# A change to a kernel

A Trainium2 kernel in Tile for eight cores. Each change is traced through the code before it is run; then its result is given, and at the end why.

## The inputs

From the reference program:

~~~python
kernel_name = 'mk_adj_resnorm_d2_adj_r2_eb3365'
~~~

The reference program's inputs, by name, type and shape, before any split over the cores:

~~~text
x: bfloat16 [3072, 128]
adj: bfloat16 [3072, 3072]
L0_gnn_w_h: bfloat16 [384, 128]
L0_gnn_w_hf: bfloat16 [256, 128]
L0_gnn_wq: bfloat16 [2, 128, 128]
L0_gnn_wk: bfloat16 [2, 128, 128]
L0_gnn_wv: bfloat16 [2, 128, 128]
L0_gnn_ffn_w: bfloat16 [2, 128, 128]
L0_gnn_ffn_b: bfloat16 [2, 128]
L1_gnn_W0: bfloat16 [3, 128, 128]
L1_gnn_b0: bfloat16 [128]
L1_gnn_W1: bfloat16 [3, 128, 128]
L1_gnn_b1: bfloat16 [128]
~~~

## The kernel

This version passes the check below.

~~~python
import concourse.bass as bass
from concourse import mybir
from concourse.masks import make_identity
BF = mybir.dt.bfloat16
F32 = mybir.dt.float32
ACT = mybir.ActivationFunctionType
ALU = mybir.AluOpType
R, T, P = 8, 3, 128
GROUPS = [list(range(8))]
ORDER = [(0, 0), (0, 1), (1, 0), (1, 1), (0, 2), (1, 2), (2, 0), (2, 1), (2, 2)]
ORDERED = {mybir.EngineType.PE, mybir.EngineType.Activation, mybir.EngineType.DVE, mybir.EngineType.Pool}
def input_shard_spec():
    return {"adj": (("core_a", "core_b", "hbm"), None)}
def kernel(tc, ins, outs):
    nc = tc.nc
    out = outs[0]
    with (
        tc.sbuf_pool(name="const", bufs=1) as cp,
        tc.sbuf_pool(name="work", bufs=2) as wp,
        tc.psum_pool(name="psum", bufs=2) as pp,
        tc.tile_pool(name="dram", bufs=1, space=bass.MemoryType.DRAM) as dp,
    ):
        Body(tc, nc, ins, out, cp, wp, pp, dp).run()
class Body:
    def __init__(self, tc, nc, ins, out, cp, wp, pp, dp):
        self.tc, self.nc, self.ins, self.out = tc, nc, ins, out
        self.cp, self.wp, self.pp, self.dp = cp, wp, pp, dp
    def c(self, shape, dt, name):
        return self.cp.tile(shape, dt, name=name, tag=name)
    def w(self, shape, dt, name, bufs=2):
        return self.wp.tile(shape, dt, name=name, tag=name, bufs=bufs)
    def bank(self, k, shape, dt, name):
        self.nps = getattr(self, "nps", 0) + 1
        return self.pp.tile(shape, dt, name=f"{name}_{self.nps}", tag=f"ps{self.nps}", bufs=1, offset=2048 * k)
    def big(self, shape, dt, name):
        self.kb = (getattr(self, "kb", -1) + 1) % len(self.slots)
        return self.bank(2 * self.slots[self.kb], shape, dt, name)
    def rot(self, shape, dt, name):
        self.kr = (getattr(self, "kr", -1) + 1) % len(self.rots)
        return self.bank(self.rots[self.kr], shape, dt, name)
    def att_ps(self, shape, dt, name):
        return self.bank(6, shape, dt, name)
    def misc(self, shape, dt, name="misc"):
        self.kmm = (getattr(self, "kmm", -1) + 1) % len(self.miscs)
        return self.bank(self.miscs[self.kmm], shape, dt, name)
    def m1(self, shape, dt, name):
        if self.late:
            self.km = 13 - getattr(self, "km", 6)
            return self.bank(self.km, shape, dt, name)
        return self.misc(shape, dt, name)
    def warm(self, n, rhs, lhs=None):
        ps = self.att_ps([P, 512], F32, "warm")
        for _ in range(n):
            self.nc.tensor.matmul(ps[:, :rhs.shape[-1]], rhs[:, :P] if lhs is None else lhs, rhs, start=True, stop=True)
    def load(self):
        nc, ins = self.nc, self.ins
        self.A = [self.c([P, 3072], BF, f"A{c}") for c in range(T)]
        adj = ins["adj"][:, :].rearrange("(p t) j -> p t j", t=T)
        self.xall = self.c([P, R, T, P], BF, "xall")
        x = ins["x"][:, :].rearrange("(r p t) f -> p r (t f)", r=R, t=T)
        xv = self.xall[:].rearrange("p r t f -> p r (t f)")
        sy, ac = nc.sync, nc.scalar
        for h, q in enumerate((sy, ac)):
            q.dma_start(out=xv[:, h * 4:(h + 1) * 4], in_=x[:, h * 4:(h + 1) * 4])
        self.wh = self.c([P, 3, P], BF, "wh")
        ac.dma_start(out=self.wh[:], in_=ins["L0_gnn_w_h"][:, :].rearrange("(i p) f -> p i f", p=P))
        self.whf = self.c([P, 2, P], BF, "whf")
        ac.dma_start(out=self.whf[:], in_=ins["L0_gnn_w_hf"][:, :].rearrange("(i p) f -> p i f", p=P))
        for h in range(2):
            sy.dma_start(out=self.A[0][:, h * 1536:(h + 1) * 1536], in_=adj[:, 0, h * 1536:(h + 1) * 1536])
        self.nat = {}
        sy.dma_start(out=self.A[1][:], in_=adj[:, 1, :])
        for n in ("wk", "wv", "wq", "ffn_w"):
            self.nat[n] = self.c([P, 2, P], BF, "nat_" + n)
            if n == "ffn_w":
                sy.dma_start(out=self.A[2][:], in_=adj[:, 2, :])
            sy.dma_start(out=self.nat[n][:], in_=ins["L0_gnn_" + n][:, :, :].rearrange("b o f -> o b f"))
        self.fb = self.c([1, 2, P], BF, "fb")
        sy.dma_start(out=self.fb[:], in_=ins["L0_gnn_ffn_b"][:, :].rearrange("(o b) f -> o b f", o=1))
        self.W = {}
        for l in range(2):
            self.W[l] = self.c([P, 3, P], BF, f"W{l}")
            sy.dma_start(out=self.W[l][:], in_=ins[f"L1_gnn_W{l}"][:, :, :].rearrange("k f o -> f k o"))
        self.bb = self.c([1, P], BF, "bb")
        sy.dma_start(out=self.bb[:], in_=ins["L1_gnn_b0"][:].rearrange("(o f) -> o f", o=1))
        sy.dma_start(out=self.b1[0:1, :], in_=ins["L1_gnn_b1"][:].rearrange("(o f) -> o f", o=1))
    def consts(self):
        nc = self.nc
        self.idb = self.c([P, P], BF, "idb")
        self.idf = self.c([P, P], F32, "idf")
        make_identity(nc, self.idb[:])
        make_identity(nc, self.idf[:])
        self.wz = self.c([P, P], BF, "wz")
        nc.vector.memset(self.wz[:], 0.5)
        self.mhalf = self.c([P, 1], F32, "mhalf")
        nc.vector.memset(self.mhalf[:], -0.5)
        self.mone = self.c([P, 1], F32, "mone")
        nc.vector.memset(self.mone[:], -1.0)
        self.xe = self.c([P, P + 1], F32, "xe")
        nc.vector.memset(self.xe[:, P:], (1e-6 * P) ** 0.5)
        self.ones = self.c([2, P], BF, "ones")
        nc.vector.memset(self.ones[:], 1.0)
        iot = self.c([P, 24], mybir.dt.int32, "iot")
        nc.gpsimd.iota(iot[:], pattern=[[1, 24]], base=0, channel_multiplier=0)
        self.iota = self.c([P, 24], F32, "iota")
        nc.gpsimd.tensor_copy(self.iota[:], iot[:])
        self.st = [self.c([P, 9], F32, f"st{i}") for i in range(2 * T)]
        for st in self.st:
            nc.gpsimd.memset(st[:, 6:8], 0.0)
            nc.gpsimd.memset(st[:, 8:9], 1e-5 * P)
        warm = self.c([P, 1], F32, "warmt")
        nc.scalar.activation(warm[:], self.mhalf[:], ACT.Tanh)
        self.warm(26, self.wz[:])
        pid = nc.scalar.partition_id()
        self.xl = self.c([P, T * P], BF, "xl")
        nc.scalar.copy(
            self.xl[:], self.xall[:].rearrange("p r t f -> p r (t f)")[:, bass.ds(pid, 1), :].rearrange("p o f -> p (o f)")
        )
    def setup(self):
        nc = self.nc
        V, S, PE = nc.vector, nc.scalar, nc.tensor
        G = self.att_ps([P, 512], F32, "G")
        for i in range(24):
            s = self.xall[:, i // 3, i % 3, :]
            PE.matmul(G[:, :P], s, s, start=(i == 0), stop=(i == 23))
        Gf = self.c([P, P], F32, "Gf")
        V.tensor_copy(Gf[:], G[:, :P])
        ps = self.rot([P, 3, P], BF, "xlps")
        for c in range(T):
            PE.transpose(ps[:, c, :], self.xl[:, c * P:(c + 1) * P], self.idb[:])
        xlT = self.c([P, 3, P], BF, "xlT")
        xlTf = self.c([P, 3, P], F32, "xlTf")
        S.copy(xlTf[:], ps[:])
        self.adj_quarter(0, 0)
        self.adj_quarter(0, 1)
        gx = self.rot([P, T * P], F32, "Gx")
        for c in range(T):
            PE.matmul(gx[:, c * P:(c + 1) * P], xlTf[:, c, :], Gf[:], start=True, stop=True)
        cn2 = self.c([P, T], F32, "cn2")
        rcn = self.c([P, T], F32, "rcn")
        for c in range(T):
            junk = self.w([P, P], F32, "junk")
            V.tensor_tensor_reduce(junk[:], gx[:, c * P:(c + 1) * P], self.xl[:, c * P:(c + 1) * P], 1.0, 0.0, ALU.mult, ALU.add, cn2[:, c:c + 1])
        nc.gpsimd.tensor_tensor(rcn[:], cn2[:], self.mhalf[:].to_broadcast([P, T]), ALU.pow)
        S.copy(xlT[:], ps[:])
        self.adj_quarter(0, 2)
        self.adj_quarter(0, 3)
        wps = self.rot([P, 4, P], BF, "wtps")
        for i, src in enumerate((self.whf[:, 0, :], self.whf[:, 1, :], self.wh[:, 1, :], self.wh[:, 2, :])):
            PE.transpose(wps[:, i, :], src, self.idb[:])
        wt = self.c([P, 4, P], BF, "wt")
        V.tensor_copy(wt[:], wps[:])
        self.xlT, self.wt = xlT, wt
        self.gxs = self.c([P, T, P], F32, "gxs")
        for c in range(T):
            S.mul(self.gxs[:, c, :], gx[:, c * P:(c + 1) * P], rcn[:, c:c + 1])
    def attw(self, b):
        nc, V = self.nc, self.nc.vector
        ps = self.rot([P, 3, P], BF, f"wt_{b}")
        for i, n in enumerate(("wk", "wv", "wq")):
            nc.tensor.transpose(ps[:, i, :], self.nat[n][:, b, :], self.idb[:])
        wqd = self.c([P, 2, 2, 64], BF, f"wqd{b}")
        wkd = self.c([P, 2, 2, 64], BF, f"wkd{b}")
        wv = self.c([P, P], BF, f"wv{b}")
        hd = [ps[:, i, :].rearrange("p (h d) -> p h d", h=2) for i in (0, 2)]
        for d in range(2):
            V.tensor_copy(wkd[:, :, d, :], hd[0])
        V.tensor_copy(wv[:], ps[:, 1, :])
        for d in range(2):
            V.tensor_copy(wqd[:, :, d, :], hd[1])
        self.wqd.append(wqd)
        self.wkd.append(wkd)
        self.wv.append(wv)
    def ffw(self):
        ps = self.rot([P, 2, P], BF, "ffps")
        for b in range(2):
            self.nc.tensor.transpose(ps[:, b, :], self.nat["ffn_w"][:, b, :], self.idb[:])
        ff = self.c([P, 2, P], F32, "ff")
        self.nc.vector.tensor_copy(ff[:], ps[:])
        self.ffT = [ff[:, b, :] for b in range(2)]
        yield
        ps = self.rot([P, 2], F32, "bbps")
        self.nc.tensor.matmul(ps[:, 0:1], self.bb[:], self.ones[0:1, 0:1], start=True, stop=True)
        self.nc.tensor.matmul(ps[:, 1:2], self.fb[:, 0, :], self.ones[0:1, 0:1], start=True, stop=True)
        self.b0T = self.c([P, 1], F32, "b0T")
        self.nc.vector.tensor_copy(self.b0T[:], ps[:, 0:1])
        self.nfb = self.c([P, 1], F32, "nfb")
        self.nc.vector.tensor_scalar(self.nfb[:], ps[:, 1:2], -1.0, None, ALU.mult)
        yield
        ps = self.rot([P, P], F32, "fbps")
        self.nc.tensor.matmul(ps[:], self.ones[0:1, :], self.fb[:, 1, :], start=True, stop=True)
        self.fbb = self.c([P, P], F32, "fbb")
        self.nfbb = self.c([P, P], F32, "nfbb")
        self.nc.vector.tensor_copy(self.fbb[:], ps[:])
        self.nc.vector.tensor_scalar(self.nfbb[:], ps[:], -1.0, None, ALU.mult)
        yield
        ctr = self.c([P, P], BF, "ctr")
        self.nc.gpsimd.tensor_scalar(ctr[:], self.idb[:], -1.0 / P, None, ALU.add)
        ps = self.rot([P, P], F32, "W2cps")
        self.nc.tensor.matmul(ps[:], ctr[:], self.W2x[0][:], start=True, stop=True)
        self.W2c = self.c([P, P], BF, "W2c")
        self.nc.vector.tensor_copy(self.W2c[:], ps[:])
        yield
    def adj_quarter(self, c, u):
        nc = self.nc
        A = self.A[c][:].rearrange("q (r p t) -> q r t p", r=R, t=T)
        if u == 0:
            self.adjT.append(self.c([P, R, T, P], BF, f"adjT{c}"))
        ps = self.rot([P, 2 * T, P], BF, "adjps")
        for i in range(2):
            for t in range(T):
                nc.tensor.transpose(ps[:, i * T + t, :], A[:, u * 2 + i, t, :], self.idb[:])
        dst = self.adjT[c][:, u * 2:u * 2 + 2, :, :].rearrange("p r t n -> p (r t) n")
        (nc.vector.tensor_copy if u % 2 and (c, u) != (2, 3) else nc.scalar.copy)(dst, ps[:])
    def y_part(self, c, hook=None):
        nc, PE = self.nc, self.nc.tensor
        Y = self.rot([P, P], F32, "Yps")
        for i in range(24):
            if i == 12 and hook:
                hook()
            if c == 0 and i == 12:
                Wps = self.rot([P, 2 * P], F32, "Wps")
                PE.matmul(Wps[:], self.wh[:, 0, :], self.wt[:, 0:2, :].rearrange("p a b -> p (a b)"), start=True, stop=True)
                self.Wf = self.c([P, 2 * P], F32, "Wf")
                nc.vector.tensor_copy(self.Wf[:], Wps[:])
            PE.matmul(Y[:], self.xall[:, i // T, i % T, :], self.adjT[c][:, i // T, i % T, :], start=(i == 0), stop=False)
        PE.matmul(Y[:], self.gxs[:, c, :], self.idf[:], start=False, stop=True)
        Yf = self.w([P, P], F32, "Yf")
        nc.vector.tensor_copy(Yf[:], Y[:])
        self.Yf[c] = Yf
    def f_part(self, c):
        nc, PE, V = self.nc, self.nc.tensor, self.nc.vector
        f0 = self.rot([P, P], F32, "f0")[:]
        PE.matmul(f0, self.wt[:, 2, :], self.xlT[:, c, :], start=True, stop=False)
        PE.matmul(f0, self.Wf[:, :P], self.Yf[c][:], start=False, stop=True)
        r0 = self.w([P, P], F32, "r0")
        V.tensor_scalar(r0[:], f0, 0.0, None, ALU.max)
        f12 = self.rot([P, 2, P], F32, "f12")
        f1, f2 = f12[:, 0, :], f12[:, 1, :]
        PE.matmul(f2, self.wt[:, 3, :], self.xlT[:, c, :], start=True, stop=True)
        PE.matmul(f1, self.Wf[:, P:], self.Yf[c][:], start=True, stop=True)
        t1 = self.w([P, P], F32, "t1")
        V.tensor_tensor(t1[:], r0[:], f1, ALU.mult)
        xh = self.w([P, P], BF, "xTh", bufs=3)
        V.tensor_tensor(xh[:], t1[:], f2, ALU.add)
        xT = self.c([P, P], F32, f"x0_{c}")
        V.tensor_tensor(xT[:], t1[:], f2, ALU.add)
        self.xT[c], self.xh[c] = xT, xh
    def send(self, dst, src, sem, pat):
        self.nsend += 1
        self.cc.remote_dma_broadcast_einops(dst, src, remote_sem=sem, repeat=pat, local_sem=self.s_loc)
        self.sent.append(src)
    def prepare(self, b, c):
        nc, V = self.nc, self.nc.vector
        xh = self.xh[c]
        kk = self.misc([P, 3 * P], F32, "kk")
        for h in range(2):
            nc.tensor.matmul(kk[:, h * P:(h + 1) * P], self.wkd[b][:, h, :, :].rearrange("p a d -> p (a d)"), xh[:], start=True, stop=True)
        nc.tensor.matmul(kk[:, 2 * P:], xh[:], self.wv[b][:], start=True, stop=True)
        kv = self.c([P, 3 * P], BF, f"kv{b}{c}")
        V.tensor_copy(kv[:], kk[:])
        self.send(self.KV[b][c][:], kv[:, :2 * P], self.s_kv[b][c], "R p f -> S p R f")
        self.cc.wait_inc(self.s_kv[b][c], 16, acquire=[self.KV[b][c][:]])
        self.send(self.VV[b][c][:], kv[:, 2 * P:], self.s_vv[b][c], "R p f -> S p R f")
        self.cc.wait_inc(self.s_vv[b][c], 16, acquire=[self.VV[b][c][:]])
        xlo = self.w([P, P], BF, "xTl")
        V.tensor_tensor(xlo[:], self.xT[c][:], xh[:], ALU.subtract)
        yield
        qps = self.misc([P, 2 * P], F32, "qps")
        for h in range(2):
            w = self.wqd[b][:, h, :, :].rearrange("p a d -> p (a d)")
            nc.tensor.matmul(qps[:, h * P:(h + 1) * P], w, xh[:], start=True, stop=False)
            nc.tensor.matmul(qps[:, h * P:(h + 1) * P], w, xlo[:], start=False, stop=True)
        QQ = self.c([P, 2 * P], BF, f"QQ{b}{c}")
        V.tensor_copy(QQ[:], qps[:])
        V.tensor_tensor(QQ[64:, :], qps[64:, :], QQ[64:, :], ALU.subtract)
        self.QQ[b, c] = QQ
        yield
    def epilogue(self, b, c, att):
        nc, V = self.nc, self.nc.vector
        last = (b, c) == (1, T - 1)
        cp = nc.scalar.copy if last else V.tensor_copy
        af = self.w([P, P], F32, "af")
        cp(af[:], att)
        if b == 0:
            xpb = self.w([P, P], F32, "xpb")
            V.tensor_scalar(xpb[:], self.xT[c][:], self.nfb[:], None, ALU.subtract)
        yield 2 if b else 3
        ps = self.m1([P, P], F32, "aT")
        nc.tensor.transpose(ps[:], af[:], self.idf[:])
        aT = self.w([P, P], F32, "aTs")
        cp(aT[:], ps[:])
        yield 1 if b else 2
        z = self.m1([P, P], F32, "z")
        if b == 0:
            nc.tensor.matmul(z[:], self.ffT[b], aT[:], start=True, stop=True)
            xh = self.w([P, P], BF, "xTh", bufs=3)
            V.scalar_tensor_tensor(xh[:], z[:], self.nfb[:], xpb[:], ALU.max, ALU.add)
            xT = self.c([P, P], F32, f"x1_{c}")
            V.scalar_tensor_tensor(xT[:], z[:], self.nfb[:], xpb[:], ALU.max, ALU.add)
            self.xT[c], self.xh[c] = xT, xh
            yield 2
            for _ in self.prepare(1, c):
                yield 2
            xp = self.m1([P, P], F32, "xn1ps")
            nc.tensor.transpose(xp[:], xT[:], self.idf[:])
            xn = self.c([P, P], F32, f"xn1_{c}")
            if c < T - 1:
                V.tensor_tensor(xn[:], xp[:], self.fbb[:], ALU.add)
            else:
                V.tensor_copy(xn[:], xp[:])
            self.xN[c] = xn
            return
        x = self.xe[:, :P] if last else self.c([P, P], F32, f"x2_{c}")
        zm = self.w([P, P], F32, "zm")
        junk = self.w([P, P], F32, "junk")
        fl2 = self.w([P, 1], F32, "fl2")
        rfl = self.w([P, 1], F32, "rfl")
        xb = self.c([P, P], BF, f"xb{c}")
        xn = self.w([P, P], F32, "xn")
        xs = self.c([P, 2 * P], BF, f"xns{c}")
        if last:
            nc.tensor.matmul(z[:], self.ones[0:1, :], self.fb[:, b, :], start=True, stop=False)
            nc.tensor.matmul(z[:], aT[:], self.ffT[b], start=False, stop=True)
            nc.scalar.activation(zm[:], z[:], ACT.Relu)
            nc.gpsimd.tensor_tensor(x[:], zm[:], self.xN[c][:], ALU.add)
            nc.scalar.activation(self.w([P, P + 1], F32, "junke")[:], self.xe[:], ACT.Square, accum_out=fl2[:])
            nc.gpsimd.tensor_tensor(rfl[:], fl2[:], self.mhalf[:], ALU.pow)
            yield 1
            nc.scalar.mul(xn[:], x[:], rfl[:])
        else:
            nc.tensor.matmul(z[:], aT[:], self.ffT[b], start=True, stop=True)
            V.tensor_tensor(zm[:], z[:], self.nfbb[:], ALU.max)
            V.tensor_tensor(x[:], zm[:], self.xN[c][:], ALU.add)
            V.tensor_tensor_reduce(junk[:], x[:], x[:], 1.0, 1e-6 * P, ALU.mult, ALU.add, fl2[:])
            nc.gpsimd.tensor_tensor(rfl[:], fl2[:], self.mhalf[:], ALU.pow)
            yield 3
            V.tensor_scalar(xn[:], x[:], rfl[:], None, ALU.mult)
        nc.gpsimd.tensor_copy(xb[:], x[:])
        yield 1 + c
        ps = self.m1([P, P], F32, "xnT")
        nc.tensor.transpose(ps[:], xn[:], self.idf[:])
        cp(xs[:, :P], ps[:])
        hi, lo = (x[:] for x in self.XN[c])
        self.send(hi, xs[:, :P], self.s_xn[c][0], "R p f -> S p R f")
        if c:
            self.cc.wait_inc(self.s_xn[c][0], 16, acquire=[hi])
        V.tensor_tensor(xs[:, P:], ps[:], xs[:, :P], ALU.subtract)
        self.xns[c] = xs
        self.send(lo, xs[:, P:], self.s_xn[c][1], "R p f -> S p R f")
        if c:
            self.cc.wait_inc(self.s_xn[c][1], 16, acquire=[lo])
        else:
            self.cc.wait_inc(self.s_xn[c][1], 32, acquire=[hi, lo])
        self.send(self.XD[c * R * P:(c + 1) * R * P, :].rearrange("(r p) f -> r p f", r=R), xb[:], self.s_xd, "R p f -> S R p f")
        if last:
            self.cc.wait_inc(self.s_xd, 48, acquire=[self.XD[:, :]])
    def advance(self, g):
        d = next(g, None)
        if d is None:
            self.side.remove(g)
        else:
            self.due[g] = self.half + d
    def halfstep(self):
        self.half += 1
        for g in list(self.side):
            if self.due[g] <= self.half:
                self.advance(g)
    def score(self, un):
        nc = self.nc
        b, c, t, u = un
        sc = self.big([P, 4, 2, P], F32, "sc")
        for i in range(4):
            for h in range(2):
                nc.tensor.matmul(sc[:, i, h, :], self.KV[b][t][:, u * 4 + i, h * P:(h + 1) * P], self.QQ[b, c][:, h * P:(h + 1) * P], start=True, stop=True)
        S = self.w([P, 4, 2, P], BF, "S", bufs=4)
        nc.scalar.activation(S[:], sc[:], ACT.Tanh)
        return S
    def av(self, un, S):
        nc = self.nc
        b, c, t, u = un
        if (b, c) not in self.att:
            self.att[b, c] = self.bank(5 + (b + c) % 2, [P, P], F32, "att")
            self.seen[b, c] = 0
        att = self.att[b, c]
        for i in range(4):
            for h in range(2):
                k = self.seen[b, c]
                self.seen[b, c] += 1
                nc.tensor.matmul(
                    att[:, h * 64:(h + 1) * 64], S[:, i, h, :],
                    self.VV[b][t][:, u * 4 + i, h * 64:(h + 1) * 64],
                    start=(k == 0), stop=(k == 47), skip_group_check=True,
                )
        if self.seen[b, c] == 48:
            g = self.epilogue(b, c, att[:])
            self.side.append(g)
            self.advance(g)
    def unit(self):
        un = self.units.pop(0)
        self.pend.append((un, self.score(un)))
        self.halfstep()
        if len(self.pend) > 2:
            self.av(*self.pend.pop(0))
        self.halfstep()
    def fill(self, n, data, k=3):
        ps = self.bank(k, [P, 512], F32, "fill")
        for _ in range(n):
            self.nc.tensor.matmul(ps[:], self.idb[:], data[:, :512], start=True, stop=True)
    def attention(self):
        while self.units:
            self.unit()
    def cos(self):
        nc, V = self.nc, self.nc.vector
        self.slots = [0, 1, 2]
        self.cand = [self.c([P, T, 8], F32, f"cand{c}") for c in range(T)]
        self.ci = [self.c([P, T, 8], mybir.dt.uint32, f"ci{c}") for c in range(T)]
        self.Zt = [self.c([P, T], F32, f"Zt{c}") for c in range(T)]
        self.kb = 1
        exs = [self.c([P, 1024], BF, f"ex{i}") for i in range(2)]
        def mm(i, ps, *parts):
            c, t = ORDER[i]
            lh, ll = self.xns[c][:, :P], self.xns[c][:, P:]
            hi, lo = self.XN[t]
            for part, u in parts:
                w = slice(u * 4, (u + 1) * 4)
                if part == "hi":
                    nc.tensor.matmul(ps[:, u, :], lh, hi[:, w, :], start=True, stop=False)
                    nc.tensor.matmul(ps[:, u, :], ll, hi[:, w, :], start=False, stop=False)
                else:
                    nc.tensor.matmul(ps[:, u, :], lh, lo[:, w, :], start=False, stop=True)
        def vmax(i, ps):
            c, t = ORDER[i]
            V.max(self.cand[c][:, t, :], ps[:].rearrange("p a b -> p (a b)"))
        def soft(i, ps):
            c, t = ORDER[i]
            nm = self.w([P, 1], F32, "nm")
            nc.scalar.mul(nm[:], self.cand[c][:, t, 0:1], -1.0)
            nc.scalar.activation(exs[i % 2][:], ps[:].rearrange("p a b -> p (a b)"), ACT.Exp, bias=nm[:], scale=1.0, accum_out=self.Zt[c][:, t:t + 1])
        def index(i, ps):
            c, t = ORDER[i]
            V.max_index(self.ci[c][:, t, :], self.cand[c][:, t, :], ps[:].rearrange("p a b -> p (a b)"))
        n = len(ORDER)
        ps = [None] * n
        def scan(i):
            ps[i] = self.big([P, 2, 512], F32, "cosps")
            mm(i, ps[i], ("hi", 0), ("hi", 1), ("lo", 0), ("lo", 1))
        def to(g, mark):
            while next(g) != mark:
                pass
        def zipped(gs, mark):
            gs = list(gs)
            while gs:
                for g in list(gs):
                    if next(g) == mark:
                        gs.remove(g)
        top = {c: self.top3(c) for c in range(T)}
        self.halfstep()
        while self.side:
            self.halfstep()
        scan(0)
        self.av(*self.pend.pop(0))
        self.av(*self.pend.pop(0))
        (tail,) = self.side
        self.late = True
        vmax(0, ps[0])
        self.advance(tail)
        ps[1] = self.big([P, 2, 512], F32, "cosps")
        mm(1, ps[1], ("hi", 0), ("hi", 1))
        index(0, ps[0])
        self.advance(tail)
        soft(0, ps[0])
        self.advance(tail)
        mm(1, ps[1], ("lo", 0), ("lo", 1))
        scan(2)
        vmax(1, ps[1])
        index(1, ps[1])
        self.advance(tail)
        soft(1, ps[1])
        for i in (2, 3):
            if i > 2:
                scan(i)
            vmax(i, ps[i])
            index(i, ps[i])
            soft(i, ps[i])
        g0, g1, g2 = (self.top3(c) for c in range(T))
        scan(4)
        vmax(4, ps[4])
        to(g0, "max")
        index(4, ps[4])
        to(g0, "rank")
        soft(4, ps[4])
        scan(5)
        vmax(5, ps[5])
        to(g0, "pos")
        for _ in range(2):
            next(g0)
        to(g1, "max")
        to(g0, "A")
        index(5, ps[5])
        to(g1, "rank")
        soft(5, ps[5])
        next(g0)
        to(g1, "pos")
        next(g0)
        next(g1)
        next(g1)
        to(g0, "B")
        to(g1, "A")
        scan(6)
        vmax(6, ps[6])
        next(g1)
        next(g0)
        next(g1)
        next(g0)
        to(g1, "B")
        to(g0, "C")
        scan(7)
        vmax(7, ps[7])
        soft(7, ps[7])
        scan(8)
        vmax(8, ps[8])
        next(g1)
        next(g0)
        to(g1, "C")
        index(6, ps[6])
        to(g2, "max")
        to(g0, "S")
        index(7, ps[7])
        soft(6, ps[6])
        to(g0, "D")
        to(g0, "E")
        to(g2, "rank")
        to(g2, "pos")
        index(8, ps[8])
        to(g2, "A")
        next(g1)
        to(g1, "S")
        to(g0, "F")
        soft(8, ps[8])
        self.mid = lambda mark: to(g1, mark)
        self.rest = lambda mark: to(g2, mark)
        self.both = lambda mark: zipped((g0, g1), mark)
    def top3(self, c):
        nc, V = self.nc, self.nc.vector
        cand, Zt = self.cand[c], self.Zt[c]
        cf = cand[:].rearrange("p t e -> p (t e)")
        v8 = self.w([P, 8], F32, "v8")
        V.max(v8[:], cf)
        yield "max"
        nv = self.w([P, 1], F32, "nv")
        nc.scalar.mul(nv[:], v8[:, 0:1], -1.0)
        wt = self.w([P, T], F32, "wtz")
        nc.scalar.activation(wt[:], cand[:, :, 0], ACT.Exp, bias=nv[:], scale=1.0)
        e3 = self.w([P, 3], F32, "e3")
        nc.scalar.activation(e3[:], v8[:, 0:3], ACT.Exp, bias=nv[:], scale=1.0)
        pos = self.w([P, 8], mybir.dt.uint32, "pos")
        V.max_index(pos[:], v8[:], cf)
        yield "rank"
        posf = self.w([P, 3], F32, "posf")
        ofs = self.w([P, 3], mybir.dt.uint32, "ofs")
        if c == T - 1:
            yield "pos"
        V.tensor_copy(posf[:], pos[:, 0:3])
        V.tensor_scalar(ofs[:], pos[:, 0:3], 24, 7, ALU.bitwise_and, ALU.logical_shift_left)
        if c < T - 1:
            yield "pos"
        ci = self.ci[c][:].rearrange("p t e -> p (t e)")
        nb, idxf = [], []
        def pick(k):
            junk = self.w([P, 24], F32, "junk24")
            idxf.append(self.w([P, 1], F32, f"idxf{k}"))
            V.scalar_tensor_tensor(junk[:], self.iota[:], posf[:, k:k + 1], ci, ALU.is_equal, ALU.mult, accum_out=idxf[k][:])
        def gather(k):
            idx = self.w([P, 1], mybir.dt.uint32, f"idx{k}")
            V.tensor_tensor(idx[:], idxf[k][:], ofs[:, k:k + 1], ALU.add)
            g = self.w([P, P], BF, f"nb{k}", bufs=3)
            nc.gpsimd.indirect_dma_start(
                out=g[:], out_offset=None, in_=self.XD[:, :],
                in_offset=bass.IndirectOffsetOnAxis(ap=idx[:], axis=0),
            )
            nb.append(g)
        pick(0)
        yield
        pick(1)
        yield
        gather(0)
        pick(2)
        yield
        gather(1)
        gather(2)
        yield "A"
        Z = self.w([P, 1], F32, "Z")
        jz = self.w([P, T], F32, "jz")
        V.tensor_tensor_reduce(jz[:], wt[:], Zt[:], 1.0, 0.0, ALU.mult, ALU.add, Z[:])
        yield
        rz = self.w([P, 1], F32, "rz")
        V.reciprocal(rz[:], Z[:])
        yield
        nrz = self.w([P, 1], F32, "nrz")
        nc.scalar.mul(nrz[:], rz[:], -1.0)
        cw = self.w([P, 3], F32, "cw")
        cs = self.w([P, 1], F32, "cs")
        nc.scalar.activation(cw[:], e3[:], ACT.Exp, bias=nrz[:], scale=rz[:], accum_out=cs[:])
        yield "B"
        rc = self.w([P, 1], F32, "rc")
        V.reciprocal(rc[:], cs[:])
        yield
        cwn = self.w([P, 3], F32, "cwn")
        V.tensor_scalar(cwn[:], cw[:], rc[:], None, ALU.mult)
        yield
        yield "N"
        dg = self.w([P, 3, P], BF, "dg", bufs=3)
        for k in range(3):
            nc.scalar.mul(dg[:, k, :], self.idb[:], cwn[:, k:k + 1])
        yield "C"
        own = self.bank((6, 7, 6)[c], [P, 3, P], F32, "yps")
        two = self.bank(5, [P, 3, P], F32, "ypsT") if c else own
        y, yT, up = own[:, 0, :], two[:, 1, :], two[:, 2, :]
        xl = self.xl[:, c * P:(c + 1) * P]
        nc.tensor.matmul(y[:], self.idb[:], xl, start=True, stop=False)
        for k in range(3):
            nc.tensor.matmul(y[:], dg[:, k, :], nb[k][:], start=False, stop=(k == 2))
        nc.tensor.matmul(yT[:], xl, self.idb[:], start=True, stop=False)
        for k in range(3):
            nc.tensor.matmul(yT[:], nb[k][:], dg[:, k, :], start=False, stop=(k == 2))
        ys = self.w([P, P], BF, "ysT")
        mv, rs = yield from self.stats(self.st[c], y, lambda: nc.scalar.copy(ys[:], yT[:]))
        yield "S"
        nc.tensor.matmul(up[:], ys[:], self.W2c[:], start=True, stop=True)
        yield "D"
        u = self.c([P, P], BF, f"u0{c}")
        nc.scalar.mul(u[:], up[:], rs[:])
        self.send(self.U[0][c][:], u[:], self.s_u[0][c], "R p f -> S p R f")
        self.cc.wait_inc(self.s_u[0][c], 16, acquire=[self.U[0][c][:]])
        yield "E"
        xb = self.w([P, P], BF, "xcb", bufs=3)
        V.tensor_scalar(xb[:], y[:], mv[:, 0:1], rs[:], ALU.subtract, ALU.mult)
        yield
        x1 = self.c([P, P], F32, f"xr_{c}")
        V.tensor_scalar(x1[:], y[:], mv[:, 0:1], rs[:], ALU.subtract, ALU.mult)
        self.x1[c] = x1
        yield "F"
        ps = self.bank((3, 4, 7)[c], [P, P], BF, "xcT")
        nc.tensor.transpose(ps[:], xb[:], self.idb[:])
        xT = self.c([P, P], BF, f"xcT0{c}")
        nc.scalar.copy(xT[:], ps[:])
        self.xcT[0][c] = xT
        yield "G"
    def stats(self, st, y, also):
        nc, V = self.nc, self.nc.vector
        V.bn_stats(st[:, 0:6], y[:])
        also()
        yield
        mv = self.w([P, 2], F32, "mv", bufs=3)
        V.bn_aggr(mv[:], st[:])
        rs = self.w([P, 1], F32, "rs", bufs=3)
        nc.gpsimd.tensor_tensor(rs[:], mv[:, 1:2], self.mhalf[:], ALU.pow)
        yield
        return mv, rs
    def conv_in(self, l, c, xT):
        nc = self.nc
        self.xcT[l][c] = xT
        up = self.bank((6, 7, 6)[c], [P, P], F32, "ups")
        nc.tensor.matmul(up[:], xT[:], self.W2x[l][:], start=True, stop=True)
        u = self.c([P, P], BF, f"u{l}{c}")
        nc.scalar.copy(u[:], up[:])
        self.send(self.U[l][c][:], u[:], self.s_u[l][c], "R p f -> S p R f")
        self.cc.wait_inc(self.s_u[l][c], 16, acquire=[self.U[l][c][:]])
    def accs(self, base):
        return [dict(ps=self.bank(base + c, [P, P], F32, "acc"), n=0) for c in range(T)]
    def mm(self, a, l, r, last):
        self.nc.tensor.matmul(a["ps"][:], l, r, start=(a["n"] == 0), stop=last)
        a["n"] += 1
    def extra(self, a, pairs):
        for l, r in pairs:
            self.mm(a, l, r, False)
    def parts(self, acc, src, transposed, *order):
        for c, t in order:
            for r in range(R):
                a, s = self.adjT[c][:, r, t, :], src[t][:, r, :]
                l, m = (s, a) if transposed else (a, s)
                self.mm(acc[c], l, m, t == T - 1 and r == R - 1)
    def l1(self):
        nc, V = self.nc, self.nc.vector
        W, U, Y = self.W, self.U, self.Y
        x0, x1 = self.xcT
        def fin_y(l, c, acc):
            y = self.c([P, P], BF, f"yy{l}{c}")
            nc.scalar.copy(y[:], acc[c]["ps"][:])
            self.send(Y[l][c][:], y[:], self.s_y[l][c], "R p f -> S p R f")
            self.cc.wait_inc(self.s_y[l][c], 16, acquire=[Y[l][c][:]])
        def elu(c, acc):
            a = acc[c]["ps"][:]
            e = self.w([P, P], F32, "elu", bufs=3)
            nc.scalar.activation(e[:], a, ACT.Exp, bias=self.b0T[:], scale=1.0)
            e2 = self.w([P, P], F32, "elu2", bufs=3)
            V.tensor_scalar(e2[:], e[:], 1.0, -1.0, ALU.min, ALU.add)
            hT = self.c([P, P], BF, f"xcT1{c}")
            V.scalar_tensor_tensor(hT[:], a, self.b0T[:], e2[:], ALU.add, ALU.max)
            return hT
        def out(c, acc):
            a = acc[c]["ps"][:]
            e = self.w([P, P], F32, "elu", bufs=3)
            nc.scalar.activation(e[:], a, ACT.Exp, bias=self.mone[:], scale=1.0)
            yield
            h = self.w([P, P], F32, "hh", bufs=3)
            V.scalar_tensor_tensor(h[:], e[:], 1.0, a, ALU.min, ALU.max)
            yield
            y = self.w([P, P], F32, "yo", bufs=3)
            V.tensor_tensor(y[:], h[:], self.x1[c][:], ALU.add)
            yield
            st = self.st[T + c]
            V.bn_stats(st[:, 0:6], y[:])
            yield
            mv = self.w([P, 2], F32, "mv3", bufs=3)
            V.bn_aggr(mv[:], st[:])
            rs = self.w([P, 1], F32, "rs3", bufs=3)
            nc.gpsimd.tensor_tensor(rs[:], mv[:, 1:2], self.mhalf[:], ALU.pow)
            yield
            yield
            o = self.c([P, P], BF, f"o{c}")
            V.tensor_scalar(o[:], y[:], mv[:, 0:1], rs[:], ALU.subtract, ALU.mult)
            self.send(self.O[:, :, c, :], o[:], self.s_o[c], "R p f -> S p R f")
            self.cc.wait_inc(self.s_o[c], 16, acquire=[self.O[:, :, c, :]])
            yield
        A = self.accs(0)
        self.parts(A, U[0], False, (0, 0), (1, 0))
        self.mid("D")
        self.fill(3, self.A[0], 4)
        self.parts(A, U[0], False, (2, 0))
        self.fill(4, self.A[0], 4)
        self.rest("B")
        self.rest("N")
        self.mid("E")
        self.rest("C")
        self.rest("S")
        self.mid("F")
        self.rest("D")
        self.rest("E")
        self.parts(A, U[0], False, (0, 1), (1, 1))
        self.both("G")
        self.parts(A, U[0], False, (2, 1))
        for c in (0, 1):
            self.extra(A[c], [(x0[c][:], W[0][:, 1, :])])
        self.rest("F")
        self.parts(A, U[0], False, (0, 2))
        fin_y(0, 0, A)
        self.rest("G")
        self.parts(A, U[0], False, (1, 2))
        fin_y(0, 1, A)
        self.extra(A[2], [(x0[2][:], W[0][:, 1, :])])
        self.parts(A, U[0], False, (2, 2))
        fin_y(0, 2, A)
        B = self.accs(3)
        for c in range(T):
            self.extra(B[c], [(self.W02[0][:], x0[c][:])])
        self.parts(B, Y[0], True, (0, 0), (0, 1), (0, 2))
        h0 = elu(0, B)
        self.parts(B, Y[0], True, (1, 0), (1, 1), (1, 2))
        self.conv_in(1, 0, h0)
        h1 = elu(1, B)
        self.parts(B, Y[0], True, (2, 0), (2, 1), (2, 2))
        self.conv_in(1, 1, h1)
        h2 = elu(2, B)
        C = self.accs(0)
        for c in range(2):
            self.extra(C[c], [(x1[c][:], W[1][:, 1, :])])
        self.parts(C, U[1], False, (0, 0), (1, 0))
        self.conv_in(1, 2, h2)
        self.extra(C[2], [(x1[2][:], W[1][:, 1, :])])
        self.parts(C, U[1], False, (2, 0), (0, 1), (1, 1), (2, 1), (0, 2))
        fin_y(1, 0, C)
        self.parts(C, U[1], False, (1, 2))
        fin_y(1, 1, C)
        self.parts(C, U[1], False, (2, 2))
        fin_y(1, 2, C)
        D = self.accs(3)
        for c in range(T):
            self.extra(D[c], [
                (x1[c][:], self.W02[1][:]), (self.ones[:], self.b1[:]),
            ])
        self.parts(D, Y[1], False, (0, 0), (0, 1), (0, 2))
        g = [out(c, D) for c in range(T)]
        next(g[0])
        self.parts(D, Y[1], False, (1, 0), (1, 1), (1, 2))
        next(g[1])
        self.parts(D, Y[1], False, (2, 0), (2, 1), (2, 2))
        for i in (0, 0, 0, 0, 0, 1, 1, 0, 1, 1, 1, 2, 2, 2, 1):
            next(g[i])
        ov = self.out[:, :].rearrange("(r p t) f -> p r t f", r=R, t=T)
        nc.sync.dma_start(out=ov[:, :, 0:2, :], in_=self.O[:, :, 0:2, :])
        for _ in g[2]:
            pass
        nc.sync.dma_start(out=ov[:, :, 2, :], in_=self.O[:, :, 2, :])
    def run(self):
        nc, tc = self.nc, self.tc
        self.xT, self.xh, self.xN, self.QQ, self.xns, self.x1 = {}, {}, {}, {}, {}, {}
        self.fy, self.Yf, self.att, self.side = {}, {}, {}, []
        self.xcT = [{}, {}]
        self.seen = {}
        self.late = False
        self.due, self.half = {}, 0
        self.miscs = [7, 6]
        self.slots, self.rots = [0, 1], [0, 1, 2, 3, 4, 5]
        self.units = [(b, c, t, u) for b in range(2) for c, t in ORDER for u in range(2)]
        self.pend = []
        self.KV = [[self.c([P, R, 2 * P], BF, f"KV{b}{t}") for t in range(T)] for b in range(2)]
        self.VV = [[self.c([P, R, P], BF, f"VV{b}{t}") for t in range(T)] for b in range(2)]
        self.XN = [[self.c([P, R, P], BF, f"XN{t}{i}") for i in range(2)] for t in range(T)]
        self.XD = self.dp.tile([T * R * P, P], BF, name="XD")
        self.U = [[self.c([P, R, P], BF, f"U{l}{t}") for t in range(T)] for l in range(2)]
        self.Y = [[self.c([P, R, P], BF, f"Y{l}{t}") for t in range(T)] for l in range(2)]
        self.O = self.c([P, R, T, P], BF, "O")
        bufs = [x[:] for b in (*self.KV, *self.VV) for x in b] + [x[:] for g in self.XN for x in g] + [self.XD[:, :]]
        bufs += [x[:] for g in (*self.U, *self.Y) for x in g] + [self.O[:]]
        self.b1 = self.c([2, P], BF, "b1")
        nc.vector.memset(self.b1[:], 1.0)
        self.load()
        with tc.manual_schedule(engines=ORDERED):
            self.consts()
            with tc.collective(replica_groups=GROUPS, shared_outs=bufs, sems=34) as cc:
                self.cc = cc
                s = iter(cc.sems)
                self.s_kv = [[next(s) for _ in range(T)] for _ in range(2)]
                self.s_vv = [[next(s) for _ in range(T)] for _ in range(2)]
                self.s_xn = [(a := next(s), next(s) if t else a) for t in range(T)]
                self.s_xd = next(s)
                self.s_u = [[next(s) for _ in range(T)] for _ in range(2)]
                self.s_y = [[next(s) for _ in range(T)] for _ in range(2)]
                self.s_o = [next(s) for _ in range(T)]
                self.s_loc = next(s)
                self.nsend, self.sent = 0, []
                self.body()
                cc.wait_inc(
                    self.s_loc, self.nsend * nc.gpsimd.remote_dma_broadcast_local_sem_inc,
                    acquire_for_writing=self.sent, block_collective=True,
                )
    def body(self):
        nc = self.nc
        self.adjT, self.wqd, self.wkd, self.wv = [], [], [], []
        self.setup()
        p = [self.prepare(0, c) for c in range(T)]
        self.y_part(0)
        self.adj_quarter(1, 0)
        self.f_part(0)
        self.attw(0)
        self.adj_quarter(1, 1)
        self.adj_quarter(1, 2)
        next(p[0])
        self.adj_quarter(1, 3)
        self.y_part(1)
        self.adj_quarter(2, 0)
        self.f_part(1)
        next(p[0])
        self.adj_quarter(2, 1)
        self.adj_quarter(2, 2)
        next(p[1])
        self.adj_quarter(2, 3)
        self.rots = [4, 5]
        self.unit()
        self.y_part(2, lambda: self.unit())
        self.unit()
        self.rots = [4, 6]
        self.miscs = [7]
        next(p[1])
        self.f_part(2)
        self.rots = [4]
        self.unit()
        self.miscs = [4]
        next(p[2])
        self.miscs = [7]
        self.unit()
        self.W02, self.W2x = [], []
        for l in range(2):
            n = self.c([P, P], BF, f"W02{l}")
            nc.gpsimd.tensor_tensor(n[:], self.W[l][:, 0, :], self.W[l][:, 2, :], ALU.subtract)
            self.W02.append(n)
            n = self.c([P, P], BF, f"W2x{l}")
            nc.gpsimd.tensor_scalar(n[:], self.W[l][:, 2, :], 2.0, None, ALU.mult)
            self.W2x.append(n)
        self.attw(1)
        ff = self.ffw()
        for g in (ff, ff, ff, p[2], ff):
            self.unit()
            next(g)
        self.miscs = [4, 7]
        self.attention()
        self.rots = [4, 5]
        self.cos()
        self.l1()
~~~

## The check

Each version is built for the chip and then run in the instruction-level simulator with its race detector on. The run must end, and the outputs must be finite and agree with the reference within bounds. A version can fail by a data race, a semaphore race, a deadlock, NaN or inf, wrong values, a read of memory that it has not written, or a refusal by the build. The simulator fills memory that was never written with NaN and refuses most reads of bytes that still belong to an earlier tile. Tile gives a tile its slot at its first write; tiles of one tag take their slots in the order in which the code first writes them, while other ready work may be reordered; a deadlock over slots is found when the kernel is built.

## Change 1, to the kernel above

~~~diff
--- before.py
+++ after.py
@@ -286,12 +286,18 @@
             xpb = self.w([P, P], F32, "xpb")
             V.tensor_scalar(xpb[:], self.xT[c][:], self.nfb[:], None, ALU.subtract)
         yield 2 if b else 3
-        ps = self.m1([P, P], F32, "aT")
-        nc.tensor.transpose(ps[:], af[:], self.idf[:])
+        if last:
+            self.km = 6
+        ps = self.m1([P, P], F32, "aT")[:]
+        nc.tensor.transpose(ps, af[:], self.idf[:])
+        if last:
+            z = self.m1([P, P], F32, "z")
+            nc.tensor.matmul(z[:], self.ones[0:1, :], self.fb[:, b, :], start=True, stop=False)
         aT = self.w([P, P], F32, "aTs")
-        cp(aT[:], ps[:])
+        cp(aT[:], ps)
         yield 1 if b else 2
-        z = self.m1([P, P], F32, "z")
+        if not last:
+            z = self.m1([P, P], F32, "z")
         if b == 0:
             nc.tensor.matmul(z[:], self.ffT[b], aT[:], start=True, stop=True)
             xh = self.w([P, P], BF, "xTh", bufs=3)
@@ -320,7 +326,6 @@
         xn = self.w([P, P], F32, "xn")
         xs = self.c([P, 2 * P], BF, f"xns{c}")
         if last:
-            nc.tensor.matmul(z[:], self.ones[0:1, :], self.fb[:, b, :], start=True, stop=False)
             nc.tensor.matmul(z[:], aT[:], self.ffT[b], start=False, stop=True)
             nc.scalar.activation(zm[:], z[:], ACT.Relu)
             nc.gpsimd.tensor_tensor(x[:], zm[:], self.xN[c][:], ALU.add)
@@ -345,6 +350,8 @@
         self.send(hi, xs[:, :P], self.s_xn[c][0], "R p f -> S p R f")
         if c:
             self.cc.wait_inc(self.s_xn[c][0], 16, acquire=[hi])
+        if last:
+            yield 1
         V.tensor_tensor(xs[:, P:], ps[:], xs[:, :P], ALU.subtract)
         self.xns[c] = xs
         self.send(lo, xs[:, P:], self.s_xn[c][1], "R p f -> S p R f")
@@ -408,8 +415,10 @@
         for _ in range(n):
             self.nc.tensor.matmul(ps[:], self.idb[:], data[:, :512], start=True, stop=True)
     def attention(self):
-        while self.units:
+        while len(self.units) > 1:
             self.unit()
+        un = self.units.pop(0)
+        self.pend.append((un, self.score(un)))
     def cos(self):
         nc, V = self.nc, self.nc.vector
         self.slots = [0, 1, 2]
@@ -459,30 +468,32 @@
         while self.side:
             self.halfstep()
         scan(0)
-        self.av(*self.pend.pop(0))
-        self.av(*self.pend.pop(0))
+        while self.pend:
+            self.av(*self.pend.pop(0))
         (tail,) = self.side
         self.late = True
         vmax(0, ps[0])
+        ps[1] = self.big([P, 2, 512], F32, "cosps")
+        mm(1, ps[1], ("hi", 0))
         self.advance(tail)
-        ps[1] = self.big([P, 2, 512], F32, "cosps")
-        mm(1, ps[1], ("hi", 0), ("hi", 1))
+        mm(1, ps[1], ("hi", 1), ("lo", 0), ("lo", 1))
         index(0, ps[0])
         self.advance(tail)
         soft(0, ps[0])
         self.advance(tail)
-        mm(1, ps[1], ("lo", 0), ("lo", 1))
         scan(2)
         vmax(1, ps[1])
         index(1, ps[1])
         self.advance(tail)
         soft(1, ps[1])
-        for i in (2, 3):
-            if i > 2:
-                scan(i)
-            vmax(i, ps[i])
-            index(i, ps[i])
-            soft(i, ps[i])
+        vmax(2, ps[2])
+        index(2, ps[2])
+        soft(2, ps[2])
+        scan(3)
+        self.advance(tail)
+        vmax(3, ps[3])
+        index(3, ps[3])
+        soft(3, ps[3])
         g0, g1, g2 = (self.top3(c) for c in range(T))
         scan(4)
         vmax(4, ps[4])
~~~

### Trace

1. Hunks in order.
 - Epilogue hunk 1: for `last`, `self.km = 6`. `aT` becomes an AP by `[:]`. `z` (m1) and its bias matmul move ahead of the `aTs` copy. Other epilogues allocate `z` where they did.
 - Epilogue hunk 2: the old bias matmul is removed.
 - Epilogue hunk 3: a `yield 1` for `last` between the hi send/wait and the subtract that makes `xs[:, P:]`.
 - `attention`: the last unit is only scored, with no `av` and no halfsteps.
 - `cos`: `while self.pend` replaces two pops. Scan 1 is split as hi0 / advance / hi1, lo0, lo1. Scan 2 and scan 3 are unrolled, with one more `advance(tail)` after `scan(3)`.

2. Does the tail generator get the right number of advances? Its yields for (1,2) are: after `af` (taken inside `av` by `self.advance(g)`), after the `aTs` copy, after `rfl`, after `xb` (`yield 1 + c`), and after the hi wait, followed by the end. That leaves five resumptions after the first. `cos` calls `advance(tail)` after `mm(1, ps[1], ("hi", 0))`, after `index(0...)`, after `soft(0...)`, after `index(1...)` and after `scan(3)`, which makes five. The fifth reaches the end, `next(g, None)` gives None, and `self.side.remove(g)` runs. The lo send, the XD send and `wait_inc(self.s_xd, 48...)` are therefore all issued.

3. Is `(tail,) = self.side` still a single element? There are 36 units. `unit` keeps two in `pend`, so after 35 units two remain, and the scored 36th makes three: (1,2,1,1), (1,2,2,0), (1,2,2,1). Group (1,1) ends at index 29 overall, and its last `av` comes in unit 31. `while self.side: self.halfstep()` drains its epilogue whatever the two missing halfsteps leave over. `seen[1,2]` stands at 24 before the three pops (units 30, 31 and 32 have been done). Units 30 to 35 are six units of 8 matmuls, 48 in all. Three done are units 30, 31, 32; the pops do 33, 34, 35. The first two pops reach 32 and 40, and the third reaches 48 and starts the tail. One element results.

4. Does tag `S` have enough slots? It has `bufs=4`, and at most three are live after the last score. Unit 35's slot was unit 31's, whose `av` ran in unit 33. It is free.

5. Banks of the large tiles. Score units alternate kb 0/1, so unit 35 has kb 1, banks 2 and 3. `self.kb = 1` is set in `cos`, and the slots become [0,1,2]. Scan 0 takes slot 2 (banks 4, 5). `ps[1]` takes slot 0 (banks 0, 1), last used by unit 34. Scan 2 takes banks 2 and 3, last used by unit 35, whose Tanh was issued at its score. Scan 3 takes banks 4 and 5 after `vmax`, `index` and `soft` of 0. Each wait goes to an instruction earlier in program order, so the fixed order gives no cycle here. Banks 4 and 5 at scan 0 were used by misc tiles and by att (1,1); both belong to the epilogue drained before `scan(0)`.

6. Banks of the tail. `self.late = True` stands before the first resumption. `km = 6` makes `aT` bank 13 − 6 = 7, `z` bank 6 and `xnT` bank 7. Suspicion: att (1,2) is in bank 5 + 3 % 2 = 6, and the earlier bias matmul now writes there sooner. Its last reader is `cp(af[:], att)` on ScalarE. The transpose that reads `af` precedes the bias matmul on PE, and PE completes matmuls in order, so the read is over before bank 6 is written. Tile's slot release also depends on all accessors of att.

7. PE writing `z` while ScalarE copies `aT`: the Trainium skill's PSUM page makes a collision a matter of the same bank and quadrant. Bank 6 against bank 7 is clear of that.

8. Does the open `z` group survive? Between its bias matmul (`start=True, stop=False`) and `matmul(z[:], aT[:], self.ffT[b], start=False, stop=True)` PE runs hi1, lo0 and lo1 of scan 1, on banks 0 and 1. A start flag clears has_written bits only in the bank it writes (PSUM page), and hi1's start is in bank 1. Nothing touches bank 6 in between. The accumulation holds, and the sum keeps its order: bias, then product. The operands `ones[0:1, :]` and `fb[:, b, :]` are both [1, P] BF, written in `consts` and `load`.

9. Is `z` bound on every path? For `last` it is bound in the early branch. For others it is bound by `if not last:` ahead of `if b == 0`. The AP `ps` in `cp(aT[:], ps)` is the same view as before. It is later rebound by `ps = self.m1([P, P], F32, "xnT")`, a tile, and `ps[:]` fits there.

10. The split of scan 1: regions u = 0 and u = 1 are one bank each (512 F32). Bank 0 gets hi0 (start), then lo0 (stop); bank 1 gets hi1, then lo1. `vmax(1...)` comes after `scan(2)`, by which time all are issued. XN[1] was acquired in the drained epilogue (1,1).

11. `xnT` now lives over the new yield. It is read by ScalarE for `xs[:, :P]` and later by VectorE in the subtract. In between come soft 1, vmax/index/soft 2 and scan 3 on banks 4 and 5; the first later tile on bank 7 is top3(1)'s `own`, issued far later. Bank 7 is undisturbed. `xs[:, P:]` is disjoint from the bytes that the hi send reads.

12. Are consumers behind the later lo? Scan 3 is ORDER[3] = (1,1): `xns[1]` and XN[1]. XN[2] is first read at scan 4 = (0,2), after the fifth advance issued both `wait_inc(self.s_xn[2][0]...)` and `[1]`. `xns[2]` is first read at scan 6. XD is first gathered in g0 after scan 5. Every order holds.

13. Semaphores: `s_xn[2][0]` and `s_xn[2][1]` are distinct (`next(s) if t else a`), each with one send and one wait of 16. The sequence hi send, hi wait, lo send, lo wait, XD send, XD wait is unchanged, and between the halves no other send is issued. All cores run the same order, and each sends before it waits. `nsend` is unchanged.

14. Work tags: `nm` (2) and `exs[i % 2]` keep their soft order 0, 1, 2, 3. VectorE takes the subtract between `index(2)` and `vmax(3)`; its input `xs[:, :P]` comes from a ScalarE copy issued before soft 1. No wait points forward.

15. Weighing: no fault was found. The riskiest new access is the early bias matmul into bank 6, where att has just been read; it is closed by `nc.tensor.transpose(ps, af[:], self.idf[:])` standing ahead of it on PE. The forecast is a pass, with the same arithmetic in another issue order.

Verdict before the run: it passes the check (chance of passing: 92 in 100).

### Result

The version passed the check.

## Why change 1 passed

A near version deadlocked:

~~~text
concourse.bass_interp.DeadlockException: Deadlock detected!
Tile ypsT_116_1848 (needed by I-1853, InstMatmult from kernel.py::635) is waiting for a slot of tag 'ps116' of pool 'psum' (bufs=1); live tiles on the bytes of that tag's free slots: cosps_113_1763.
If tiles on the same bytes must be live at the same time, give one of them other bytes, for example with offset= or a larger ring window.
Core 0, ins I-1854, InstMatmult from kernel.py::637 deadlocked waiting for instruction I-1853, InstMatmult from kernel.py::635 to start in instruction I-1854
[cut]
~~~

From that version to this one:

~~~diff
--- before.py
+++ after.py
@@ -288,10 +288,10 @@
         yield 2 if b else 3
         if last:
-            pz = self.m1([P, 2, P], F32, "aT")
-            ps, z = pz[:, 0, :], pz[:, 1, :]
-            nc.tensor.matmul(z, self.ones[0:1, :], self.fb[:, b, :], start=True, stop=False)
-        else:
-            ps = self.m1([P, P], F32, "aT")[:]
+            self.km = 6
+        ps = self.m1([P, P], F32, "aT")[:]
         nc.tensor.transpose(ps, af[:], self.idf[:])
+        if last:
+            z = self.m1([P, P], F32, "z")
+            nc.tensor.matmul(z[:], self.ones[0:1, :], self.fb[:, b, :], start=True, stop=False)
         aT = self.w([P, P], F32, "aTs")
         cp(aT[:], ps)
@@ -327,6 +327,6 @@
         xs = self.c([P, 2 * P], BF, f"xns{c}")
         if last:
-            nc.tensor.matmul(z, aT[:], self.ffT[b], start=False, stop=True)
-            nc.scalar.activation(zm[:], z, ACT.Relu)
+            nc.tensor.matmul(z[:], aT[:], self.ffT[b], start=False, stop=True)
+            nc.scalar.activation(zm[:], z[:], ACT.Relu)
             nc.gpsimd.tensor_tensor(x[:], zm[:], self.xN[c][:], ALU.add)
             nc.scalar.activation(self.w([P, P + 1], F32, "junke")[:], self.xe[:], ACT.Square, accum_out=fl2[:])
@@ -418,4 +418,6 @@
         while len(self.units) > 1:
             self.unit()
+        un = self.units.pop(0)
+        self.pend.append((un, self.score(un)))
     def cos(self):
         nc, V = self.nc, self.nc.vector
@@ -463,6 +465,4 @@
                         gs.remove(g)
         top = {c: self.top3(c) for c in range(T)}
-        un = self.units.pop(0)
-        self.pend.append((un, self.score(un)))
         self.halfstep()
         while self.side:
~~~

The change could most easily break the bank rotation. `big` advances `self.kb` at every call, and `top3` puts its `two` tile at fixed bank 5 for c = 1. Here the last `score` runs in `attention`, with slots [0, 1]. `cos` then resets `self.kb = 1`, so scans 0 to 8 take slots 2, 0, 1, 2, 0, 1, 2, 0, 1. Bank 5 was last held by scan 6, and `vmax(6...)`, `index(6...)` and `soft(6...)` all precede the `next(g1)` just before `to(g1, "S")`, where `ypsT` is first written. Scan 8 holds banks 2 and 3.

The near version popped the last unit inside `cos`, after that reset. Its score took slot 2, so scan 8 also fell on slot 2, banks 4 and 5. Counting tiles from the message, `cosps_113` is scan 8, 114 is g0's `yps`, 115 g1's `yps` and 116 `ypsT`. The matmul into `ypsT_116` waits for scan 8's release, which needs `soft(8, ps[8])`. ScalarE reaches that only after the `ys` copy of `yT`, which needs this matmul. The engines in `ORDERED` keep code order, so the cycle closes.

The rule is from the message and the check text: a tile gets its slot only when the tiles written earlier on its bytes are released. The build found it, so nothing reached a chip.

The trace in hindsight. The forecast was right. Step 5 decided it: it puts the last score on banks 2 and 3 and scan 0 on slot 2, which fixes the rotation. It follows banks only through scan 3, so the real risk, `ypsT` on bank 5 against scan 8, was never tested; step 15 names the bias matmul into bank 6 instead. One detail of step 12 is false: the fifth advance does not issue both waits. The new `yield 1` stands after the hi wait, so the fourth advance issues the wait on `s_xn[2][0]` and the fifth only the one on `s_xn[2][1]`. Both still come before scan 4, so that step's conclusion holds. Recounted and agreeing: 36 units, 24 then 48 matmuls, five advances, banks 7, 6 and 7 for `aT`, `z` and `xnT`. The result settles in the simulator the doubts of steps 6, 8 and 12; the chip was not run. Step 6's remark that slot release depends on all accessors fits the message. No step rested on left-out lines.

To carry over. When a call that advances a rotating PSUM bank counter moves across the point where the counter is reset, recount every later tile of the rotation to its last use, and compare it with the tiles pinned to fixed banks, under the fixed order of each engine.
